# A change to a kernel

A Trainium2 kernel in raw Bass. Each change is traced through the code before it is run; then its result is given, and at the end why.

## The inputs

From the reference program:

~~~python
kernel_name = 'mk_hybrid_d1_jaxref_r8_850f54'
~~~

The reference program's inputs, by name, type and shape:

~~~text
L0_attn_a_x: float32 [2, 1024, 128]
L0_attn_a_norm_w: float32 [128]
L0_attn_a_in_w: float32 [512, 128]
L0_attn_a_in_b: float32 [512]
L0_attn_a_dwa_k: float32 [256, 1, 4]
L0_attn_a_dwa_b: float32 [256]
L0_attn_a_A: float32 [256, 16]
L0_attn_a_Bm: float32 [16, 256]
L0_attn_a_sym_k: float32 [256, 1, 9]
L0_attn_a_sym_b: float32 [256]
L0_attn_a_pw_w: float32 [256, 256]
L0_attn_a_pw_b: float32 [256]
L0_attn_a_ha_w: float32 [128, 256]
L0_attn_a_ha_b: float32 [128]
L0_attn_a_hb_w: float32 [128, 256]
L0_attn_a_hb_b: float32 [128]
L0_attn_a_fuse_w: float32 [256, 256]
L0_attn_a_fuse_b: float32 [256]
L0_attn_a_out_w: float32 [128, 256]
L0_attn_a_out_b: float32 [128]
L0_attn_b_qkv_w: float32 [384, 128]
L0_attn_b_qkv_b: float32 [384]
L0_attn_b_out_w: float32 [128, 128]
L0_attn_b_out_b: float32 [128]
L0_ffn_fast_b: float32 [16, 16]
L0_ffn_w_fc: float32 [512, 128]
L0_ffn_w_proj: float32 [128, 512]
L0_ffn_u: float32 [512, 16]
L0_ffn_v: float32 [16, 128]
L0_ffn_gate: float32 []
~~~

## The kernel

This version passes the check below. Parts that the changes do not touch are left out, as marked.

~~~python
import itertools
from contextlib import ExitStack
import concourse.bass as bass
from concourse import mybir
F32 = mybir.dt.float32
F32R = mybir.dt.float32r
ALU = mybir.AluOpType
ACT = mybir.ActivationFunctionType
AX = mybir.AxisListType
P = 128
B, L, D = 2, 1024, 128
NT = B * L // P
BT = L // P
CH = 512
NCH = B * L // CH
TC = CH // P
DI = 2 * D
KC = DI // P
DS = 16
DC = 4
KS = 9
PAD = 4
LP = L + 2 * PAD
HID = 512
KH = HID // P
RANK = 16
H, HD = 16, 8
QH = 4
GQ = H // QH
NQ = B * GQ
PARTS = 2
RJ = 2
HALF = 64
SHIFT_ROW = HALF - PARTS
NBUF = 3
NV = 2
VW = 32
VPAD = 16
VB = VPAD + VW
EPS_LN, EPS_RMS = 1e-5, 1e-6
SCALE = float(HD) ** -0.5
NI = 2 * NQ
NR = 3
NPB = 4
EBANKS = (0, 1, 3)
O_BANK = 2
MBANKS = ((4, 5), (6, 7))
HT = QH * TC
NU = NI * HT
LEAD = 8
TURN_MAX_AT = 2
TURN_O_AT = 2
COPY_O_AFTER = 2
HEADS = (2, 3, 0, 1)
LAST_HEAD = 1
LATE_HEADS = (2, 0, 3, 1)
LATE_EBANKS = (4, 5)
def has_units(hn, s):
    return HT * (hn + 1) + LEAD + 2 * s < NU
def heads(hn, s):
    return HEADS if has_units(hn, s) else LATE_HEADS
def plan():
    e, m = itertools.count(), itertools.count()
    exps, turned_max, units, turned_o = {}, {}, {}, {}
    for u in range(HT + LEAD):
        if u == HT + TURN_MAX_AT:
            turned_max[0] = next(e)
        units[u] = next(m)
    for hn in range(NI):
        for s in range(BT):
            u = HT * (hn + 1) + LEAD + 2 * s
            if u % HT == TURN_MAX_AT and hn + 1 < NI:
                turned_max[hn + 1] = next(e)
            if s == TURN_O_AT and hn % 2 == 0 and hn:
                turned_o[hn // 2 - 1] = next(m)
            for j in heads(hn, s):
                exps[hn, s, j] = next(e)
            if u < NU:
                units[u], units[u + 1] = next(m), next(m)
    turned_o[NQ - 1] = next(m)
    return exps, turned_max, units, turned_o
E_EXP, E_TURN_MAX, M_UNIT, M_TURN_O = plan()
E_LATE = E_EXP[NI - 2, (NU - HT * (NI - 1) - LEAD) // 2 + 1, LATE_HEADS[0]]
PROJECT_AT = (2, 3)
SHIFT = 16 * PARTS * 2
LOADS = 16 * 2 * PARTS * 2
LATE_LOADS = 16 * PARTS * 2
STORED = 16 * 2 * PARTS
IN_B, SYM_B, DWA_B, PW_B, HA_B, HB_B, FU_B, NORM, BQ, BK, SYM_X = 0, 4, 6, 8, 10, 11, 12, 14, 15, 16, 17
QD = P // 4
NVEC = SYM_X + 4
ROW_B = 2 * P + KC * DS
TURN_MIX, TURN_F1, TURN_QKV, TURN_F2 = (NCH * i for i in range(4))
TOK_MIX, TOK_F1, TOK_V, TOK_AO, TOK_F2 = [0, 1, 2, 3], [4, 5, 8, 9], [6, 7, 10, 11], [12, 13, 14, 15], [16, 17, 18, 19]
VAR0 = (0, 2, 2 + NCH, 2 + 2 * NCH)
WIDE_IN = 0
IN_ORDER = [(0, 2), (0, 3), (1, 2), (1, 3), (0, 0), (0, 1), (1, 0), (1, 1)]
WIDE_Y = WIDE_IN + 4 * NCH
WIDE_F1 = WIDE_Y + KC * NCH
WBX_READY, CB_READY, WP_READY = 16, 19, 21
Y_BANKS = (2, 3, 4, 5, 6, 0, 1, 7)
CONV_BANKS = (0, 1, 6, 7)
WIDE_QK = WIDE_F1 + KH * NCH
WIDE_F2 = WIDE_QK + 2 * NCH
def e_bank(slot):
    if slot < E_LATE:
        return EBANKS[slot % len(EBANKS)]
    at = (slot - E_LATE) % (len(EBANKS) + len(LATE_EBANKS))
    return EBANKS[(E_LATE + at) % len(EBANKS)] if at < len(EBANKS) else LATE_EBANKS[at - len(EBANKS)]
def m_banks(slot):
    return MBANKS[slot % 2]
def build(nc, ins, out):
    x_d, norm_w, in_w, in_b, dwa_k, dwa_b, A_d, Bm_d, sym_k, sym_b, pw_w, pw_b, ha_w, ha_b, hb_w, hb_b, \
        fuse_w, fuse_b, out_w, out_b, qkv_w, qkv_b, ao_w, ao_b, fb_d, wfc_d, wproj_d, u_d, v_d, gate_d = ins
    ctx = ExitStack()
    with ctx:
        def sb(name, shape, dt=F32):
            return ctx.enter_context(nc.sbuf_tensor(name, shape, dt))
        def sem(name):
            return ctx.enter_context(nc.semaphore(name))
# ... lines 121 to 142 left out
        ident = sb("ident", [P, P])
# ... lines 144 to 149 left out
        att_T = sb("att_T", [P, 4, P])
# ... lines 151 to 174 left out
        hT = sb("hT", [P, B * L])
# ... lines 176 to 186 left out
        v_tok = us[:, :, :].rearrange("p b l -> p (b l)")[:, 0:NT * H * HD].rearrange("p (i d) -> p i d", i=NT)
# ... lines 188 to 200 left out
        qk_s = [attn_f[:, 0:2 * PARTS * CH], gate_f[:, NR * CH:(NR + 2 * PARTS) * CH]]
        qk_s = [b.rearrange("p (w i c) -> p w i c", w=2, i=PARTS) for b in qk_s]
# ... lines 203 to 211 left out
        ps = [ctx.enter_context(nc.psum_tensor(f"ps{i}", [P, 2 * CH], F32)) for i in range(4)]
        def bank(i):
            return ps[i // 2][:, i % 2 * CH:(i % 2 + 1) * CH]
        def pair(i):
            return ps[i // 2][:, :]
        q_scr = nc.dram_tensor("q_scr", [PARTS, B, 2, 2 * GQ * HD, RJ, CH], F32, kind="Internal").ap()
        k_scr = nc.dram_tensor("k_scr", [PARTS, B, 2 * GQ * HD, RJ, 2, CH], F32, kind="Internal").ap()
# ... lines 219 to 229 left out
        turn_mm, turned = sem("turn_mm"), sem("turned")
        wide_mm, wide_read = sem("wide_mm"), sem("wide_read")
        tok_mm, tok_read = sem("tok_mm"), sem("tok_read")
        u_mm, u_read, conv_done, silu_done = sem("u_mm"), sem("u_read"), sem("conv_done"), sem("silu_done")
        taps_mm, taps_silu = sem("taps_mm"), sem("taps_silu")
        sq_ready = sem("sq_ready")
        part0_ready = sem("part0_ready")
        scr_done = [sem(f"scr_done{i}") for i in range(2)]
        qk_in = [sem(f"qk_in{r}") for r in range(NBUF)]
        q1_in = [sem(f"q1_in{r}") for r in range(NBUF)]
        shift_in, v4_ready = sem("shift_in"), sem("v4_ready")
        e_mm, e_read, pv_mm = sem("e_mm"), sem("e_read"), sem("pv_mm")
        o_copied = sem("o_copied")
        m_mm, m_read, nm_ready, shift_split = sem("m_mm"), sem("m_read"), sem("nm_ready"), sem("shift_split")
# ... lines 244 to 254 left out
        def _(sp):
            def load_x(c):
                sp.dma_start(x[:, TC * c:TC * c + TC, :], x_src[:, TC * c:TC * c + TC, :]).then_inc(s_x[c], 16)
            load_x(0)
            load_x(1)
            for dst, src in ((hb_n[:, :], hb_w), (ha_n[:, :], ha_w),
                             (fu_n[:, :, :], fuse_w.rearrange("(k p) c -> p k c", p=P))):
                sp.dma_start(dst, src).then_inc(s_w_fold, 16)
            load_x(2)
            load_x(3)
            for dst, src in ((ksym[:, :, :], sym_k.rearrange("(k p) o t -> p k (o t)", p=P)),
                             (a_n[:, :, :], A_d.rearrange("(k p) s -> p k s", p=P)),
                             (kdwa[:, :, :], dwa_k.rearrange("(k p) o t -> p k (o t)", p=P))):
                sp.dma_start(dst, src).then_inc(s_w_taps, 16)
            for dst, src in ((ow_n[:, :], out_w), (bm_n[:, :], Bm_d),
                             (pw_n[:, :, :], pw_w.rearrange("(k p) c -> p k c", p=P))):
                sp.dma_start(dst, src).then_inc(s_w_mix, 16)
            sp.dma_start(u_n[:, :, :], u_d.rearrange("(m p) r -> p m r", p=P)).then_inc(s_w_ffn, 16)
            sp.dma_start(v_n[:, :], v_d).then_inc(s_w_ffn, 16)
            sp.dma_start(fb_n[:, :], fb_d).then_inc(s_w_ffn, 16)
            sp.dma_start(gate_n[:, :], gate_d.broadcast_to([RANK, 1])).then_inc(s_w_ffn, 16)
            sp.dma_start(wfc_n[:, :, :], wfc_d.rearrange("(m p) d -> p m d", p=P)).then_inc(s_w_tern, 16)
            sp.dma_start(wpr_n[:, :], wproj_d).then_inc(s_w_tern, 16)
            def store_parts(c):
                b, half = divmod(c, 2)
                for w, scr in ((0, q_scr[:, b, half, :, :, :]), (1, k_scr[:, b, :, :, half, :])):
                    sp.wait_ge(wide_read, WIDE_QK + 2 * c + w + 1)
                    for i in range(PARTS):
                        sp.dma_start(scr[i, :, :, :].rearrange("x j t -> (x j) t"),
                                     qk_s[c % 2][:, w, i, :]).then_inc(scr_done[c % 2], 16)
            def load_k(n):
                b, g = divmod(n, GQ)
                for a in range(2):
                    rows = slice((a * GQ + g) * HD, (a * GQ + g + 1) * HD)
                    for i in range(PARTS):
                        at = a * HALF + i * PARTS * HD
                        src = k_scr[:, b, rows, :, :, :].rearrange("i d j h t -> d i (j h t)")
                        dst = kt[n % NBUF][at:at + PARTS * HD, :, :, :].bitcast(F32)
                        sp.dma_start(dst.rearrange("x j h t -> x (j h t)"), src).then_inc(qk_in[n % NBUF], 16)
            def load_q(n, half):
                b, g = divmod(n, GQ)
                landed = (qk_in, q1_in)[half][n % NBUF]
                for a in range(2):
                    rows = slice((a * GQ + g) * HD, (a * GQ + g + 1) * HD)
                    for i in range(PARTS):
                        at = a * HALF + i * PARTS * HD
                        src = q_scr[i, b, half, rows, :, :].rearrange("d j t -> d (j t)")
                        dst = qt[n % NBUF][at:at + PARTS * HD, half, :, :].bitcast(F32)
                        sp.dma_start(dst.rearrange("x j t -> x (j t)"),
                                     src.unsqueeze(1).broadcast_to([HD, PARTS, RJ * CH])).then_inc(landed, 16)
            def load_quad(n):
                load_k(n)
                load_q(n, 0)
                load_q(n, 1)
            def load_shift(hn):
                sp.wait_ge(shift_split, hn + 1)
                n, half = divmod(hn, 2)
                for a in range(2):
                    for i in range(PARTS):
                        at = a * HALF + SHIFT_ROW + i
                        dst = qt[n % NBUF][at:at + 1, half, :, :].bitcast(F32)
                        sp.dma_start(dst.rearrange("a j (k p) -> a (j k) p", p=P),
                                     nm_s[a * HT // 2:(a + 1) * HT // 2, i, :]).then_inc(shift_in, 16)
            sp.wait_ge(consts_ready, 2 * NBUF + 1)
            for r in range(NBUF):
                for a in range(2):
# ... lines 321 to 324 left out
            store_parts(1)
            sp.wait_ge(scr_done[0], STORED)
            load_q(0, 0)
            sp.wait_ge(scr_done[1], STORED)
            load_k(0)
            load_q(0, 1)
# ... lines 331 to 334 left out
            for n in range(NQ):
                if 1 <= n and n + 2 < NQ:
                    sp.wait_ge(e_mm, E_EXP[2 * n - 1, BT - 1, LAST_HEAD] + 1)
                    if n + 2 == GQ:
                        for i in range(2):
                            sp.wait_ge(scr_done[i], 2 * STORED)
                    load_quad(n + 2)
                load_shift(2 * n + 1)
# ... lines 343 to 346 left out
            for c in range(NCH):
                sp.wait_ge(tok_read, TOK_F2[c] + 1)
                sp.dma_start(out_dst[:, TC * c:TC * c + TC, :], x[:, TC * c:TC * c + TC, :]).then_inc(stored, 16)
            sp.wait_ge(stored, 16 * NCH)
        @block.gpsimd
        def _(pool):
# ... lines 353 to 373 left out
            for i in range(NT):
                pool.tensor_scalar(xr[:, i, :], x[:, i, :], xr_c[:, i:i + 1], small[:, 0, 6, i:i + 1],
                                   ALU.mult, ALU.add).then_inc(xr_step, 1)
            pool.wait_ge(s_w_att, 16 * 7)
            for i in range(NT):
                pool.wait_ge(xr_step, i + 1)
                pool.tensor_tensor(xr[:, i, :], xr[:, i, :], ob_bc[:, :], ALU.add).then_inc(xr_ready, 1)
            pool.wait_ge(setup_mm, 4)
            pool.memset(ones_home, 1.0).then_inc(consts_ready, 1)
# ... lines 383 to 393 left out
            def bias_rows(c):
                tiles = slice(TC * c, TC * (c + 1))
                pool.wait_ge(xn_ready, NCH * 2 + c + 1)
                pool.tensor_tensor(x[:, tiles, :], x[:, tiles, :],
                                   aob_bc[:, :].unsqueeze(1).broadcast_to([P, TC, D]), ALU.add).then_inc(ao_biased, 1)
            pool.wait_ge(tok_read, TOK_V[-1] + 1)
            def quad_v(n):
                b, g = divmod(n, GQ)
                if n >= NV:
                    pool.wait_ge(pv_mm, 2 * BT * (n - NV + 1))
                src = v_tok[:, b * BT:(b + 1) * BT, :].rearrange("p c (j g d) -> p g c j d", g=GQ, d=HD)
                pool.tensor_copy(v4[n % NV][:, :, :, VPAD:VPAD + HD], src[:, g, :, :, :]).then_inc(v4_ready, 1)
            def split_shift(hn):
                pool.wait_ge(nm_ready, hn + 1)
                pool.tensor_tensor(nm_s[:, 1, :], nm[:, :], nm_s[:, 0, :], ALU.subtract).then_inc(shift_split, 1)
            quad_v(0)
            quad_v(1)
# ... lines 411 to 420 left out
        def _(act):
# ... lines 422 to 427 left out
            act.dma_start(vec_n[SYM_X:SYM_X + 4, :].rearrange("r (c i) -> r c i", c=NCH), sym_x).then_inc(s_vec, 16)
            def root(f, lo, hi, k=0):
                act.activation(small[:, f, k + 1, lo:hi], small[:, f, k, lo:hi], ACT.Sqrt).then_inc(std_ready, 1)
            def turn_copy(i):
                c = i % NCH
                act.wait_ge(turn_mm, i + 1)
                act.activation(hT[:, c * CH:(c + 1) * CH], bank(i % 2), ACT.Copy).then_inc(turned, 1)
            def ev(k, dst, src, func=ACT.Copy, **kw):
                act.wait_ge(setup_mm, k)
                act.activation(dst, src, func, **kw).then_inc(setup_ev, 1)
            def flat(w):
                return w[:, :, :].rearrange("p m o -> p (m o)")
            def first_std(b):
                act.wait_ge(var_ready, b + 1)
                tiles = slice(BT * b, BT * (b + 1))
                act.activation(small[:, 0, 2:4, tiles], small[:, 0, 0:2, tiles], ACT.Sqrt).then_inc(std_ready, 1)
            def sent_in(b, at):
                q, m = IN_ORDER[at]
                i = WIDE_IN + b * len(IN_ORDER) + at
                act.wait_ge(wide_mm, i + 1)
                src, bias = bank(2 + i % 4), vcol[:, IN_B + m:IN_B + m + 1]
                if m < KC:
                    act.activation(gate[:, b, m, q * CH:(q + 1) * CH], src, ACT.Sigmoid,
                                   bias=bias).then_inc(wide_read, 1)
                else:
                    act.activation(val[:, b, m - KC, PAD + q * CH:PAD + (q + 1) * CH], src, ACT.Identity,
                                   bias=bias).then_inc(wide_read, 1)
            first_std(0)
            act.wait_ge(s_norm, 16)
# ... lines 457 to 472 left out
            def silu(b):
                act.wait_ge(conv_done, 2 * (b + 1))
                act.activation(acc[:, b, 0, :], acc[:, b, 0, :], ACT.Silu).then_inc(silu_done, 1)
# ... lines 476 to 497 left out
            act.wait_ge(u_mm, 1)
            act.activation(u_q, bank(2), ACT.Copy).then_inc(u_read, 1)
            ev(11, z_s[:, :], bank(4)[0:RANK, :], ACT.Identity, scale=gate_n[:, 0:1])
            ev(12, v2[:, :], bank(5)[:, 0:KC])
            act.wait_ge(setup_mm, 13)
            act.activation(wb_T[:, :], bank(6)[:, 0:DI], ACT.Copy)
            act.activation(g_T[:, :], bank(6)[:, DI:2 * DI], ACT.Copy).then_inc(setup_ev, 1)
            for i in range(2):
                act.wait_ge(setup_mm, 14)
                act.activation(wbx_T[:, 2 * i:2 * i + 2, :].rearrange("p r o -> p (r o)"), bank(i),
                               ACT.Copy).then_inc(setup_ev, 1)
            silu(1)
            ev(15, v3[:, :], bank(7)[:, 0:1], ACT.Identity, bias=vcol[:, HA_B:HA_B + 1])
# ... lines 511 to 515 left out
            ev(18, fc_T[:, :], bank(3))
            def stds(f, c):
                act.wait_ge(var_ready, VAR0[f] + c + 1)
                root(f, TC * c, TC * (c + 1))
            def first_parts(c):
                for w in range(2):
                    i = WIDE_QK + 2 * c + w
                    act.wait_ge(wide_mm, i + 1)
                    if c >= 2:
                        act.wait_ge(scr_done[c % 2], STORED * (c // 2))
                    act.activation(qk_s[c % 2][:, w, 0, :].bitcast(F32R), bank(2 + i % 4), ACT.Identity,
                                   bias=ob_T[:, ROW_B + BQ + w:ROW_B + BQ + w + 1]).then_inc(part0_ready, 1)
            def rectify(c, wide0, sq0):
                for m in range(KH):
                    i, n = wide0 + KH * c + m, KH * c + m
                    act.wait_ge(wide_mm, i + 1)
                    if sq0 + n >= NR:
                        act.wait_ge(sq_ready, sq0 + n - NR + 1)
                    act.activation(relu[:, n % NR, :], bank(2 + i % 4), ACT.Relu).then_inc(wide_read, 1)
            stds(1, 0)
            stds(1, 1)
            turn_copy(TURN_F1)
            stds(1, 2)
            turn_copy(TURN_F1 + 1)
            rectify(0, WIDE_F1, 0)
            turn_copy(TURN_F1 + 2)
            stds(1, 3)
            rectify(1, WIDE_F1, 0)
            turn_copy(TURN_F1 + 3)
            stds(2, 0)
            rectify(2, WIDE_F1, 0)
            turn_copy(TURN_QKV)
            stds(2, 1)
            rectify(3, WIDE_F1, 0)
            turn_copy(TURN_QKV + 1)
            first_parts(0)
            first_parts(1)
            stds(2, 2)
            turn_copy(TURN_QKV + 2)
            stds(2, 3)
            first_parts(2)
            turn_copy(TURN_QKV + 3)
            first_parts(3)
            def negate(hn):
                act.wait_ge(e_mm, E_TURN_MAX[hn] + 1)
                if hn:
                    act.wait_ge(shift_in, hn * SHIFT)
                src = bank(e_bank(E_TURN_MAX[hn]))[0:HT, 0:P]
                act.activation(nm[:, :], src, ACT.Copy, scale=-1.0)
                act.activation(nm_s[:, 0, :].bitcast(F32R), src, ACT.Copy, scale=-1.0).then_inc(e_read, 1)
                act.wait_ge(e_read, E_TURN_MAX[hn] + 1)
                act.sem_inc(nm_ready, 1)
            def copy_o(n):
                act.wait_ge(pv_mm, (n + 1) * 2 * BT)
                if n:
                    act.wait_ge(m_mm, M_TURN_O[n - 1] + 1)
                act.activation(o_sb[:, :], bank(O_BANK), ACT.Copy).then_inc(o_copied, 1)
            negate(0)
            for i in range(2):
# ... lines 575 to 602 left out
        def _(dve):
            steps = [0]
            def settled(ins):
                steps[0] += 1
                ins.then_inc(dve_step, 1)
                dve.wait_ge(dve_step, steps[0])
# ... lines 609 to 621 left out
            def chunk_stats(f, c):
                stats(f, TC * c, TC * (c + 1))
            def norm(f, c):
                lo, hi = TC * c, TC * (c + 1)
                dve.wait_ge(std_ready, VAR0[f] + c + 1)
                settled(dve.reciprocal(small[:, f, 2, lo:hi], small[:, f, 1, lo:hi]))
                settled(dve.scalar_tensor_tensor(out=small[:, f, 3, lo:hi], in0=mv[:, f, lo:hi, 0], scalar=-1.0,
                                                 in1=small[:, f, 2, lo:hi], op0=ALU.mult, op1=ALU.mult))
                for i in range(lo, hi):
                    ins = dve.tensor_scalar(h[:, i, :], x[:, i, :], small[:, f, 2, i:i + 1],
                                            small[:, f, 3, i:i + 1], ALU.mult, ALU.add)
                    if i == hi - 1:
                        ins.then_inc(xn_ready, 1)
            def x_stats(c):
                dve.wait_ge(s_x[c], 16)
                for i in range(TC * c, TC * (c + 1)):
                    dve.bn_stats(st[:, 0, i, :], x[:, i, :]).then_inc(dve_step, 1)
                steps[0] += TC
            def x_vars(b):
                lo, hi = BT * b, BT * (b + 1)
                dve.wait_ge(dve_step, steps[0])
                for i in range(lo, hi):
                    dve.bn_aggr(mv[:, 0, i, :], st[:, 0, i, :]).then_inc(dve_step, 1)
                steps[0] += BT
                dve.wait_ge(dve_step, steps[0])
                settled(dve.tensor_scalar(small[:, 0, 0, lo:hi], mv[:, 0, lo:hi, 1], EPS_LN, None, ALU.add))
                dve.scalar_tensor_tensor(out=small[:, 0, 1, lo:hi], in0=small[:, 0, 0, lo:hi], scalar=EPS_RMS,
                                         in1=mv[:, 0, lo:hi, 1], op0=ALU.mult, op1=ALU.add).then_inc(var_ready, 1)
            def x_coefs(b):
                lo, hi = BT * b, BT * (b + 1)
                dve.wait_ge(std_ready, b + 1)
                settled(dve.reciprocal(small[:, 0, 4:6, lo:hi], small[:, 0, 2:4, lo:hi]))
                settled(dve.scalar_tensor_tensor(out=small[:, 0, 7, lo:hi], in0=mv[:, 0, lo:hi, 0], scalar=-1.0,
                                                 in1=small[:, 0, 5, lo:hi], op0=ALU.mult, op1=ALU.mult))
            def x_norm(c):
                for i in range(TC * c, TC * (c + 1)):
                    ins = dve.tensor_scalar(h[:, i, :], x[:, i, :], small[:, 0, 5, i:i + 1],
                                            small[:, 0, 7, i:i + 1], ALU.mult, ALU.add)
                ins.then_inc(xn_ready, 1)
# ... lines 661 to 677 left out
            x_norm(3)
            dve.tensor_scalar(xr_c[:, :], small[:, 0, 4, :], 1.0, None, ALU.add).then_inc(xr_coef, 1)
            dve.scalar_tensor_tensor(out=small[:, 0, 6, :], in0=mv[:, 0, :, 0], scalar=-1.0,
                                     in1=small[:, 0, 4, :], op0=ALU.mult, op1=ALU.mult).then_inc(xr_coef, 1)
# ... lines 682 to 706 left out
            def gated(m):
                for c in range(NCH):
                    b, q = divmod(c, 2)
                    dve.wait_ge(wide_mm, WIDE_Y + NCH * m + c + 1)
                    dve.scalar_tensor_tensor(out=gate[:, b, m, q * CH:(q + 1) * CH], in0=bank(Y_BANKS[NCH * m + c]),
                                             scalar=cb[:, m:m + 1], in1=gate[:, b, m, q * CH:(q + 1) * CH],
                                             op0=ALU.add, op1=ALU.mult).then_inc(wide_read, 1)
            def mixed(c):
                dve.wait_ge(tok_mm, TOK_MIX[c] + 1)
                dve.wait_ge(xr_ready, TC * (c + 1))
                add_tokens(TOK_MIX, c, xr)
            def add_tokens(tok, c, base):
                tiles = slice(TC * c, TC * (c + 1))
                dve.tensor_tensor(x[:, tiles, :].rearrange("p i d -> p (i d)"), bank(6 + tok[c] % 2),
                                  base[:, tiles, :].rearrange("p i d -> p (i d)"), ALU.add).then_inc(tok_read, 1)
            dve.wait_ge(setup_ev, 4)
            for b in range(B):
                dve.wait_ge(wide_read, WIDE_IN + 8 * b + 4)
                conv(b, [(0, 0, CH), (0, CH, CH)])
            dve.wait_ge(s_w_tern, 16 * 2)
            wfc = wfc_n[:, :, :]
            dve.tensor_reduce(sc[:, 0, 0:KH], wfc, AX.X, ALU.add,
                              apply_absolute_value=True).then_inc(dve_step, 1)
            steps[0] += 1
            settled(dve.tensor_reduce(sc[:, 0, KH:KH + 1], wpr_n[:, :], AX.X, ALU.add, apply_absolute_value=True))
            dve.tensor_scalar(sc[:, 1, 0:KH], sc[:, 0, 0:KH], 1.0 / D, 1e-5, ALU.mult, ALU.max).then_inc(dve_step, 1)
            steps[0] += 1
            settled(dve.tensor_scalar(sc[:, 1, KH:KH + 1], sc[:, 0, KH:KH + 1], 1.0 / HID, 1e-5, ALU.mult, ALU.max))
# ... lines 735 to 747 left out
            dve.tensor_tensor(tern_fc[:, :, :].rearrange("p m d -> p (m d)"),
                              tern_fc[:, :, :].rearrange("p m d -> p (m d)"), tern_lo[:, :],
                              ALU.subtract).then_inc(tern_ready, 1)
            dve.tensor_tensor(tern_pr[:, :], tern_pr[:, :], tern_pl[:, :], ALU.subtract).then_inc(tern_ready, 1)
            dve.wait_ge(setup_ev, CB_READY)
            gated(0)
            gated(1)
            def squares(c, wide0, tok):
                for m in range(KH):
                    i = wide0 + KH * c + m
                    dve.wait_ge(wide_read, i + 1)
                    if c >= 2 and m == 0:
                        dve.wait_ge(tok_mm, tok[c - 2] + 1)
                    r = relu[:, (KH * c + m) % NR, :]
                    dve.tensor_tensor(r2_buf[:, c % 2, m, :], r, r, ALU.mult).then_inc(sq_ready, 1)
            def take_tokens(tok, c):
                dve.wait_ge(tok_mm, tok[c] + 1)
                add_tokens(tok, c, x)
            def qkv_out(c):
                tiles = slice(TC * c, TC * (c + 1))
                for w in range(2):
                    i = WIDE_QK + 2 * c + w
                    dve.wait_ge(part0_ready, 2 * c + w + 1)
                    dve.scalar_tensor_tensor(out=qk_s[c % 2][:, w, 1, :].bitcast(F32R), in0=bank(2 + i % 4),
                                             scalar=ob_T[:, ROW_B + BQ + w:ROW_B + BQ + w + 1], in1=qk_s[c % 2][:, w, 0, :],
                                             op0=ALU.add, op1=ALU.subtract).then_inc(wide_read, 1)
                dve.wait_ge(tok_mm, TOK_V[c] + 1)
                dve.tensor_tensor(v_tok[:, tiles, :], bank(6 + TOK_V[c] % 2).rearrange("p (i d) -> p i d", d=D),
                                  bv_bc[:, :].unsqueeze(1).broadcast_to([P, TC, D]), ALU.add).then_inc(tok_read, 1)
            def mix_stats(c):
                dve.wait_ge(tok_read, TOK_MIX[c] + 1)
                chunk_stats(1, c)
            mixed(0)
            mix_stats(0)
# ... lines 782 to 784 left out
            mixed(2)
            norm(1, 1)
            mix_stats(2)
            mixed(3)
            norm(1, 2)
            mix_stats(3)
            squares(0, WIDE_F1, TOK_F1)
            norm(1, 3)
            for c in range(NCH):
                if c + 1 < NCH:
                    squares(c + 1, WIDE_F1, TOK_F1)
                if c == 2:
                    qkv_out(0)
                    qkv_out(1)
                take_tokens(TOK_F1, c)
                dve.wait_ge(tok_read, TOK_F1[c] + 1)
                chunk_stats(2, c)
                norm(2, c)
            qkv_out(2)
            qkv_out(3)
            def unit_max(u):
                item, x = divmod(u, HT)
                c, jj, a = x // 4, x // 2 % 2, x % 2
                lo, _ = m_banks(M_UNIT[u])
                if x == 0 and item >= 2:
                    dve.wait_ge(e_mm, E_TURN_MAX[item - 2] + 1)
                dve.wait_ge(m_mm, M_UNIT[u] + 1)
                at = (2 * a + jj) * TC + c
                dve.tensor_reduce(mx[:, item % 2, at:at + 1], pair(lo), AX.X, ALU.max).then_inc(m_read, 1)
            def norm_o(n):
                dve.wait_ge(m_mm, M_TURN_O[n] + 1)
                o = bank(m_banks(M_TURN_O[n])[0]).rearrange("p (c j f w) -> p c j f w", c=TC, j=QH, f=2)
                dve.reciprocal(o_rc[:, :, :, :], o[:, :, :, :, HD]).then_inc(rc_ready, 1)
                dve.wait_ge(rc_ready, n + 1)
                dst = attn[:, n, :, :].rearrange("p d (j c) -> p c j d", j=QH)
                for f in range(2):
                    ins = dve.tensor_tensor(dst[:, TC * f:TC * (f + 1), :, :], o[:, :, :, f, 0:HD],
                                            o_rc[:, :, :, f].unsqueeze(3).broadcast_to([P, TC, QH, HD]), ALU.mult)
                ins.then_inc(m_read, 1)
            def flatten(c, quads):
                b, q = divmod(c, 2)
                dst = h[:, TC * c:TC * (c + 1), :].rearrange("p d (j g w) -> p g d j w", j=QH, g=GQ)
                for g in quads:
                    src = attn[:, GQ * b + g, TC * q:TC * (q + 1), :].rearrange("p d (j w) -> p d j w", j=QH)
                    dve.tensor_copy(dst[:, g, :, :, :], src).then_inc(attn_flat, 1)
            def projected(c):
                dve.wait_ge(ao_biased, c + 1)
                take_tokens(TOK_AO, c)
                dve.wait_ge(tok_read, TOK_AO[c] + 1)
                chunk_stats(3, c)
            for u in range(NU):
                n, at = divmod(u, 2 * HT)
                if at == 2 * HT - TURN_O_AT * 2 and n:
                    norm_o(n - 1)
                unit_max(u)
            dve.wait_ge(m_read, M_TURN_O[NQ - 2] + 1)
            for c, quads in ((0, range(GQ)), (1, range(GQ)), (2, range(GQ - 1)), (3, range(GQ - 1))):
# ... lines 842 to 860 left out
        def _(pe):
# ... lines 862 to 875 left out
                    mm = pe.transpose(bank(3)[:, at:at + P], fu_n[:, o, a * P:(a + 1) * P], ident[:, :])
            mm.then_inc(setup_mm, 1)
            def turn(i, src):
                if i >= 2:
                    pe.wait_ge(turned, i - 1)
                for t in range(TC):
                    mm = pe.transpose(bank(i % 2)[:, t * P:(t + 1) * P], src(t), ident[:, :])
                mm.then_inc(turn_mm, 1)
            def turn_h(f, i):
                c = i % NCH
                pe.wait_ge(xn_ready, f * NCH + c + 1)
                turn(i, lambda t: h[:, TC * c + t, :])
            def wide(i, pairs):
                if i >= 4:
                    pe.wait_ge(wide_read, i - 3)
                for k, (w, a) in enumerate(pairs):
                    mm = pe.matmul(bank(2 + i % 4), w, a, start=(k == 0), stop=(k == len(pairs) - 1))
                mm.then_inc(wide_mm, 1)
            def tokens(i, pairs):
                if i >= 2:
                    pe.wait_ge(tok_read, i - 1)
                for t in range(TC):
                    group = pairs(t)
                    for k, (a, w) in enumerate(group):
                        mm = pe.matmul(bank(6 + i % 2)[:, t * P:(t + 1) * P], a, w,
                                       start=(k == 0), stop=(k == len(group) - 1))
                mm.then_inc(tok_mm, 1)
            def sym_taps():
                for j in range(KS):
                    for r in range(4):
                        rows = slice(QD * r, QD * (r + 1))
                        for c in range(NCH):
                            b, q = divmod(c, 2)
                            mm = pe.matmul(bank(CONV_BANKS[r])[QD * c:QD * (c + 1), :], diag[rows, j, :],
                                           val[rows, b, KC - 1, q * CH + j:q * CH + j + CH],
                                           start=(j == 0), stop=(j == KS - 1), tile_position=(QD * r, QD * c))
                mm.then_inc(taps_mm, 1)
            def causal(k):
                for t in range(DC):
                    for c in range(NCH):
                        b, q = divmod(c, 2)
                        at = PAD - 1 + t + q * CH
                        mm = pe.matmul(bank(2)[QD * c:QD * (c + 1), :], ua[:, k, QD * t:QD * (t + 1)],
                                       val[:, b, k, at:at + CH], start=(k == 0 and t == 0),
                                       stop=(k == KC - 1 and t == DC - 1), tile_position=(0, QD * c))
                if k == KC - 1:
                    mm.then_inc(u_mm, 1)
            def y_mm(m):
# ... lines 924 to 937 left out
                for r in range(4):
                    for c in range(NCH):
# ... lines 940 to 942 left out
                        if r == 3:
                            mm.then_inc(wide_mm, 1)
            for b in range(B):
                for q in range(2):
# ... lines 947 to 949 left out
                if b == 0:
                    pe.wait_ge(s_vec, 16 * 11)
                    pe.transpose(bank(7)[:, 0:NVEC], vec_n[:, :], ident[0:NVEC, 0:NVEC]).then_inc(setup_mm, 1)
                    pe.wait_ge(setup_ev, 3)
                for at, (q, m) in enumerate(IN_ORDER):
                    c = 2 * b + q
                    pe.wait_ge(turned, TURN_MIX + c + 1)
                    wide(WIDE_IN + b * len(IN_ORDER) + at, [(in_T[:, m, :], hT[:, c * CH:(c + 1) * CH])])
            pe.wait_ge(turned, TURN_MIX + NCH)
            pe.wait_ge(wide_read, WIDE_IN + 8 + 4)
            pe.wait_ge(diag_ready, 1)
            pe.wait_ge(pads_ready, 4)
            sym_taps()
            pe.wait_ge(wide_read, WIDE_IN + 8 * B)
            pe.wait_ge(s_w_mix, 16 * 3)
            for k in range(KC):
# ... lines 966 to 997 left out
            pe.wait_ge(setup_ev, 11)
            pe.matmul(bank(4)[0:RANK, :], fb_n[:, :], u_T[:, :], start=True, stop=True).then_inc(setup_mm, 1)
            for k in range(KC):
                mm = pe.matmul(bank(5)[:, k:k + 1], bm_n[:, k * P:(k + 1) * P], v1[:, :], start=True, stop=True)
            mm.then_inc(setup_mm, 1)
            pe.wait_ge(taps_silu, 4)
            pe.matmul(bank(6)[:, 0:DI], xy[:, 0:P], fu_T[:, 1, :], start=True, stop=True)
            pe.matmul(bank(6)[:, DI:2 * DI], y1rep[:, :], fu_T[:, 0, :], start=True, stop=True).then_inc(setup_mm, 1)
            for r in range(4):
                mm = pe.matmul(bank(r // 2)[:, r % 2 * DI:(r % 2 + 1) * DI], xy_x[:, r, :, :].rearrange("p c i -> p (c i)"),
# ... lines 1008 to 1022 left out
            pe.wait_ge(tern_ready, 2)
            pe.wait_ge(wide_read, WIDE_Y + 1)
            for m in range(KH):
                mm = pe.transpose(bank(2)[:, m * P:(m + 1) * P], tern_pr[:, m * P:(m + 1) * P], ident[:, :])
            mm.then_inc(setup_mm, 1)
            pe.wait_ge(wide_read, WIDE_Y + 2)
            pe.matmul(bank(3), v_n[:, :], z_s[:, :], start=True, stop=False)
            for m in range(KH):
# ... lines 1031 to 1033 left out
            for c in range(NCH):
                b, q = divmod(c, 2)
                pe.wait_ge(wide_read, WIDE_Y + NCH + (NCH if c else 1))
                tokens(TOK_MIX[c],
                       lambda t: [(gate[:, b, k, q * CH + t * P:q * CH + (t + 1) * P], ob_T[:, k * P:(k + 1) * P])
                                  for k in range(KC)])
            turn_h(1, TURN_F1)
            def fc(c, turn0, wide0):
                pe.wait_ge(turned, turn0 + c + 1)
                for m in range(KH):
                    wide(wide0 + KH * c + m, [(fc_T[:, m * P:(m + 1) * P], hT[:, c * CH:(c + 1) * CH])])
            def proj(c, sq0, tok):
                pe.wait_ge(sq_ready, sq0 + KH * (c + 1))
                tokens(tok[c], lambda t: [(r2_buf[:, c % 2, m, t * P:(t + 1) * P], wp_T[:, m, :])
                                            for m in range(KH)])
            def qk(c):
                pe.wait_ge(turned, TURN_QKV + c + 1)
                for w in range(2):
                    wide(WIDE_QK + 2 * c + w, [(att_T[:, w, :], hT[:, c * CH:(c + 1) * CH])])
            def v(c):
                tokens(TOK_V[c], lambda t: [(hT[:, c * CH + t * P:c * CH + (t + 1) * P], att_T[:, 2, :])])
            pe.wait_ge(setup_ev, WP_READY)
            fc(0, TURN_F1, WIDE_F1)
            turn_h(1, TURN_F1 + 1)
            turn_h(1, TURN_F1 + 2)
            fc(1, TURN_F1, WIDE_F1)
            proj(0, 0, TOK_F1)
            turn_h(1, TURN_F1 + 3)
            fc(2, TURN_F1, WIDE_F1)
            proj(1, 0, TOK_F1)
            turn_h(2, TURN_QKV)
            fc(3, TURN_F1, WIDE_F1)
            turn_h(2, TURN_QKV + 1)
            qk(0)
            v(0)
            qk(1)
            v(1)
            proj(2, 0, TOK_F1)
            proj(3, 0, TOK_F1)
            turn_h(2, TURN_QKV + 2)
            qk(2)
            v(2)
            turn_h(2, TURN_QKV + 3)
            qk(3)
            v(3)
            def max_unit(u):
                slot = M_UNIT[u]
                if u % (2 * HT) == 0:
                    pe.wait_ge(qk_in[u // (2 * HT) % NBUF], loads(u // (2 * HT)))
                if u % (2 * HT) == HT:
                    pe.wait_ge(q1_in[u // (2 * HT) % NBUF], (u // (2 * HT) // NBUF + 1) * LATE_LOADS)
                if slot >= len(MBANKS):
                    pe.wait_ge(m_read, slot - 1)
            def max_mm(u, keys):
                (n, half), x = divmod(u // HT, 2), u % HT
                c, jj, a = x // 4, x // 2 % 2, x % 2
                rows, r = slice(a * HALF, a * HALF + SHIFT_ROW), n % NBUF
                mm = pe.matmul(bank(m_banks(M_UNIT[u])[keys]), qt[r][rows, half, jj, c * P:(c + 1) * P],
                               kt[r][rows, jj, keys, :], start=True, stop=True)
                if keys:
                    mm.then_inc(m_mm, 1)
            def e_free(slot):
                late, narrow = slot - E_LATE, len(EBANKS)
                if narrow <= late < narrow + len(LATE_EBANKS):
                    pe.wait_ge(m_read, M_UNIT[NU - 1] + 1)
                elif slot >= narrow:
                    pe.wait_ge(e_read, slot - (narrow if late < narrow else narrow + len(LATE_EBANKS)) + 1)
            def exp_mm(hn, s, j):
                (n, half), slot = divmod(hn, 2), E_EXP[hn, s, j]
                a, jj = divmod(j, 2)
                rows, r = slice(a * HALF, (a + 1) * HALF), n % NBUF
                e_free(slot)
                pe.matmul(bank(e_bank(slot)), kt[r][rows, jj, s // TC, s % TC * P:(s % TC + 1) * P],
                          qt[r][rows, half, jj, :], start=True, stop=True).then_inc(e_mm, 1)
            def turn_max(hn):
                slot = E_TURN_MAX[hn]
                pe.wait_ge(m_read, M_UNIT[HT * hn + HT - 1] + 1)
                e_free(slot)
                pe.transpose(bank(e_bank(slot))[0:HT, 0:P], mx[:, hn % 2, :], ident[:, :]).then_inc(e_mm, 1)
            def turn_o(n):
                slot = M_TURN_O[n]
                pe.wait_ge(o_copied, n + 1)
                pe.wait_ge(m_read, slot - 1)
                for t in range(TC):
                    mm = pe.transpose(bank(m_banks(slot)[0])[:, t * P:(t + 1) * P], o_sb[:, t * P:(t + 1) * P],
                                      ident[:, :])
                mm.then_inc(m_mm, 1)
# ... lines 1121 to 1131 left out
                for j in range(QH):
                    mm = pe.matmul(bank(O_BANK)[VW * j:VW * (j + 1), cols], v4[n % NV][:, s, j, lo:lo + VW],
                                   pexp[step % NPB][:, j, cols], start=first and lo_q == 0, stop=last and hi_q == CH,
                                   tile_position=(0, VW * j))
                if hi_q == CH:
                    mm.then_inc(pv_mm, 1)
            def loads(n):
                return (n // NBUF + 1) * LOADS + 32
            def project(c):
                pe.wait_ge(attn_flat, (GQ, 2 * GQ, 4 * GQ - 1, 4 * GQ)[c])
                tokens(TOK_AO[c], lambda t: [(h[:, TC * c + t, :], att_T[:, 3, :])])
            pe.wait_ge(turned, TURN_QKV + NCH)
            pe.wait_ge(wide_read, WIDE_QK + 2 * NCH)
            pe.wait_ge(tok_read, TOK_V[-1] + 1)
            for u in range(HT + LEAD):
                if u == HT + TURN_MAX_AT:
                    turn_max(0)
                max_unit(u)
                max_mm(u, 0)
                max_mm(u, 1)
            for hn in range(NI):
                n, half = divmod(hn, 2)
                pe.wait_ge(shift_in, (hn + 1) * SHIFT)
                for s in range(BT):
                    step, u = hn * BT + s, HT * (hn + 1) + LEAD + 2 * s
                    if u % HT == TURN_MAX_AT and hn + 1 < NI:
# ... lines 1158 to 1160 left out
                    if hn == NI - 1 and s in PROJECT_AT:
                        pe.wait_ge(m_read, M_UNIT[NU - 1] + 1)
                        project(PROJECT_AT.index(s))
                    if not has_units(hn, s):
# ... lines 1165 to 1176 left out
            pv(NI * BT - 1, 0, CH)
            pe.wait_ge(tok_read, TOK_AO[1] + 1)
            turn_o(NQ - 1)
            project(2)
# ... lines 1181 to 1190 left out
_INS = ['L0_attn_a_x', 'L0_attn_a_norm_w', 'L0_attn_a_in_w', 'L0_attn_a_in_b', 'L0_attn_a_dwa_k', 'L0_attn_a_dwa_b',
# ... lines 1192 to 1196 left out
def kernel(**inputs):
# ... lines 1198 to 1202 left out
    for name in _INS:
# ... lines 1204 to 1207 left out
        args.append(nc.dram_tensor(f"in_{name}", a.shape, mybir.dt.from_np(a.dtype), kind="ExternalInput").ap())
    out = nc.dram_tensor("out", (B, L, D), F32, kind="ExternalOutput").ap()
# ... lines 1210 to 1213 left out
~~~

## The check

Each version is built for the chip and then run in the instruction-level simulator with its race detector on. The run must end, and the outputs must be finite and agree with the reference within bounds. A version can fail by a data race, a semaphore race, a deadlock, NaN or inf, wrong values, a read of memory that it has not written, or a refusal by the build. The simulator fills memory that was never written with NaN and refuses most reads of bytes that still belong to an earlier tile. The race detector takes semaphore waits and drains, with what follows from them, as order. Queue order serves between TensorE's matmuls and transposes, except in the row-tile case below; on another engine it does not order a compute instruction's write after an earlier compute instruction's read, whatever the distance. It also counts as data races, when nothing orders them, two engines on one PSUM bank and 32-partition quadrant, reads included; two matmuls from different row tiles of one tiling mode into one bank and quadrant; and two Pool instructions in which different Q7 cores both read or both write the same 16 partitions, the cores being counted from each operand's start partition. A wait on an engine's compute instruction covers its earlier compute instructions. Most reads of SBUF or PSUM bytes last written under another tensor's name are refused, padding included.

## Change 1, to the kernel above

~~~diff
--- before.py
+++ after.py
@@ -81,6 +81,7 @@
     return exps, turned_max, units, turned_o
 E_EXP, E_TURN_MAX, M_UNIT, M_TURN_O = plan()
 E_LATE = E_EXP[NI - 2, (NU - HT * (NI - 1) - LEAD) // 2 + 1, LATE_HEADS[0]]
+AMONG = 4
 PROJECT_AT = (2, 3)
 SHIFT = 16 * PARTS * 2
 LOADS = 16 * 2 * PARTS * 2
@@ -100,8 +101,8 @@
 WBX_READY, CB_READY, WP_READY = 16, 19, 21
 Y_BANKS = (2, 3, 4, 5, 6, 0, 1, 7)
 CONV_BANKS = (0, 1, 6, 7)
-WIDE_QK = WIDE_F1 + KH * NCH
-WIDE_F2 = WIDE_QK + 2 * NCH
+WIDE_F2 = WIDE_F1 + KH * NCH
+QK_BANKS = ((2, 3), (4, 5), (2, 3), (2, 3))
 def e_bank(slot):
     if slot < E_LATE:
         return EBANKS[slot % len(EBANKS)]
@@ -109,6 +110,10 @@
     return EBANKS[(E_LATE + at) % len(EBANKS)] if at < len(EBANKS) else LATE_EBANKS[at - len(EBANKS)]
 def m_banks(slot):
     return MBANKS[slot % 2]
+def turn_bank(i):
+    return 0 if i == TURN_QKV + NCH - 1 else i % 2
+def tok_bank(i):
+    return 1 if i in (TOK_F1[3], TOK_V[2], TOK_V[3]) else 6 + i % 2
 def build(nc, ins, out):
     x_d, norm_w, in_w, in_b, dwa_k, dwa_b, A_d, Bm_d, sym_k, sym_b, pw_w, pw_b, ha_w, ha_b, hb_w, hb_b, \
         fuse_w, fuse_b, out_w, out_b, qkv_w, qkv_b, ao_w, ao_b, fb_d, wfc_d, wproj_d, u_d, v_d, gate_d = ins
@@ -234,6 +239,7 @@
         taps_mm, taps_silu = sem("taps_mm"), sem("taps_silu")
         sq_ready = sem("sq_ready")
         part0_ready = sem("part0_ready")
+        qk_mm, qk_read = sem("qk_mm"), sem("qk_read")
         scr_done = [sem(f"scr_done{i}") for i in range(2)]
         qk_in = [sem(f"qk_in{r}") for r in range(NBUF)]
         q1_in = [sem(f"q1_in{r}") for r in range(NBUF)]
@@ -278,7 +284,7 @@
             def store_parts(c):
                 b, half = divmod(c, 2)
                 for w, scr in ((0, q_scr[:, b, half, :, :, :]), (1, k_scr[:, b, :, :, half, :])):
-                    sp.wait_ge(wide_read, WIDE_QK + 2 * c + w + 1)
+                    sp.wait_ge(qk_read, 2 * c + w + 1)
                     for i in range(PARTS):
                         sp.dma_start(scr[i, :, :, :].rearrange("x j t -> (x j) t"),
                                      qk_s[c % 2][:, w, i, :]).then_inc(scr_done[c % 2], 16)
@@ -431,7 +437,7 @@
             def turn_copy(i):
                 c = i % NCH
                 act.wait_ge(turn_mm, i + 1)
-                act.activation(hT[:, c * CH:(c + 1) * CH], bank(i % 2), ACT.Copy).then_inc(turned, 1)
+                act.activation(hT[:, c * CH:(c + 1) * CH], bank(turn_bank(i)), ACT.Copy).then_inc(turned, 1)
             def ev(k, dst, src, func=ACT.Copy, **kw):
                 act.wait_ge(setup_mm, k)
                 act.activation(dst, src, func, **kw).then_inc(setup_ev, 1)
@@ -519,11 +525,10 @@
                 root(f, TC * c, TC * (c + 1))
             def first_parts(c):
                 for w in range(2):
-                    i = WIDE_QK + 2 * c + w
-                    act.wait_ge(wide_mm, i + 1)
+                    act.wait_ge(qk_mm, 2 * c + w + 1)
                     if c >= 2:
                         act.wait_ge(scr_done[c % 2], STORED * (c // 2))
-                    act.activation(qk_s[c % 2][:, w, 0, :].bitcast(F32R), bank(2 + i % 4), ACT.Identity,
+                    act.activation(qk_s[c % 2][:, w, 0, :].bitcast(F32R), bank(QK_BANKS[c][w]), ACT.Identity,
                                    bias=ob_T[:, ROW_B + BQ + w:ROW_B + BQ + w + 1]).then_inc(part0_ready, 1)
             def rectify(c, wide0, sq0):
                 for m in range(KH):
@@ -538,18 +543,18 @@
             stds(1, 2)
             turn_copy(TURN_F1 + 1)
             rectify(0, WIDE_F1, 0)
-            turn_copy(TURN_F1 + 2)
             stds(1, 3)
             rectify(1, WIDE_F1, 0)
+            turn_copy(TURN_F1 + 2)
             turn_copy(TURN_F1 + 3)
             stds(2, 0)
             rectify(2, WIDE_F1, 0)
+            stds(2, 1)
             turn_copy(TURN_QKV)
-            stds(2, 1)
-            rectify(3, WIDE_F1, 0)
             turn_copy(TURN_QKV + 1)
             first_parts(0)
             first_parts(1)
+            rectify(3, WIDE_F1, 0)
             stds(2, 2)
             turn_copy(TURN_QKV + 2)
             stds(2, 3)
@@ -717,7 +722,7 @@
                 add_tokens(TOK_MIX, c, xr)
             def add_tokens(tok, c, base):
                 tiles = slice(TC * c, TC * (c + 1))
-                dve.tensor_tensor(x[:, tiles, :].rearrange("p i d -> p (i d)"), bank(6 + tok[c] % 2),
+                dve.tensor_tensor(x[:, tiles, :].rearrange("p i d -> p (i d)"), bank(tok_bank(tok[c])),
                                   base[:, tiles, :].rearrange("p i d -> p (i d)"), ALU.add).then_inc(tok_read, 1)
             dve.wait_ge(setup_ev, 4)
             for b in range(B):
@@ -766,13 +771,12 @@
             def qkv_out(c):
                 tiles = slice(TC * c, TC * (c + 1))
                 for w in range(2):
-                    i = WIDE_QK + 2 * c + w
                     dve.wait_ge(part0_ready, 2 * c + w + 1)
-                    dve.scalar_tensor_tensor(out=qk_s[c % 2][:, w, 1, :].bitcast(F32R), in0=bank(2 + i % 4),
+                    dve.scalar_tensor_tensor(out=qk_s[c % 2][:, w, 1, :].bitcast(F32R), in0=bank(QK_BANKS[c][w]),
                                              scalar=ob_T[:, ROW_B + BQ + w:ROW_B + BQ + w + 1], in1=qk_s[c % 2][:, w, 0, :],
-                                             op0=ALU.add, op1=ALU.subtract).then_inc(wide_read, 1)
+                                             op0=ALU.add, op1=ALU.subtract).then_inc(qk_read, 1)
                 dve.wait_ge(tok_mm, TOK_V[c] + 1)
-                dve.tensor_tensor(v_tok[:, tiles, :], bank(6 + TOK_V[c] % 2).rearrange("p (i d) -> p i d", d=D),
+                dve.tensor_tensor(v_tok[:, tiles, :], bank(tok_bank(TOK_V[c])).rearrange("p (i d) -> p i d", d=D),
                                   bv_bc[:, :].unsqueeze(1).broadcast_to([P, TC, D]), ALU.add).then_inc(tok_read, 1)
             def mix_stats(c):
                 dve.wait_ge(tok_read, TOK_MIX[c] + 1)
@@ -788,20 +792,6 @@
             mixed(3)
             norm(1, 2)
             mix_stats(3)
-            squares(0, WIDE_F1, TOK_F1)
-            norm(1, 3)
-            for c in range(NCH):
-                if c + 1 < NCH:
-                    squares(c + 1, WIDE_F1, TOK_F1)
-                if c == 2:
-                    qkv_out(0)
-                    qkv_out(1)
-                take_tokens(TOK_F1, c)
-                dve.wait_ge(tok_read, TOK_F1[c] + 1)
-                chunk_stats(2, c)
-                norm(2, c)
-            qkv_out(2)
-            qkv_out(3)
             def unit_max(u):
                 item, x = divmod(u, HT)
                 c, jj, a = x // 4, x // 2 % 2, x % 2
@@ -832,7 +822,29 @@
                 take_tokens(TOK_AO, c)
                 dve.wait_ge(tok_read, TOK_AO[c] + 1)
                 chunk_stats(3, c)
-            for u in range(NU):
+            def take_normed(c):
+                take_tokens(TOK_F1, c)
+                dve.wait_ge(tok_read, TOK_F1[c] + 1)
+                chunk_stats(2, c)
+                norm(2, c)
+            squares(0, WIDE_F1, TOK_F1)
+            norm(1, 3)
+            squares(1, WIDE_F1, TOK_F1)
+            take_normed(0)
+            take_normed(1)
+            squares(2, WIDE_F1, TOK_F1)
+            qkv_out(0)
+            qkv_out(1)
+            squares(3, WIDE_F1, TOK_F1)
+            take_normed(2)
+            unit_max(0)
+            take_normed(3)
+            unit_max(1)
+            qkv_out(2)
+            unit_max(2)
+            unit_max(3)
+            qkv_out(3)
+            for u in range(AMONG, NU):
                 n, at = divmod(u, 2 * HT)
                 if at == 2 * HT - TURN_O_AT * 2 and n:
                     norm_o(n - 1)
@@ -879,7 +891,7 @@
                 if i >= 2:
                     pe.wait_ge(turned, i - 1)
                 for t in range(TC):
-                    mm = pe.transpose(bank(i % 2)[:, t * P:(t + 1) * P], src(t), ident[:, :])
+                    mm = pe.transpose(bank(turn_bank(i))[:, t * P:(t + 1) * P], src(t), ident[:, :])
                 mm.then_inc(turn_mm, 1)
             def turn_h(f, i):
                 c = i % NCH
@@ -893,11 +905,11 @@
                 mm.then_inc(wide_mm, 1)
             def tokens(i, pairs):
                 if i >= 2:
-                    pe.wait_ge(tok_read, i - 1)
+                    pe.wait_ge(tok_read, i if tok_bank(i) == tok_bank(i - 1) else i - 1)
                 for t in range(TC):
                     group = pairs(t)
                     for k, (a, w) in enumerate(group):
-                        mm = pe.matmul(bank(6 + i % 2)[:, t * P:(t + 1) * P], a, w,
+                        mm = pe.matmul(bank(tok_bank(i))[:, t * P:(t + 1) * P], a, w,
                                        start=(k == 0), stop=(k == len(group) - 1))
                 mm.then_inc(tok_mm, 1)
             def sym_taps():
@@ -1048,34 +1060,15 @@
                                             for m in range(KH)])
             def qk(c):
                 pe.wait_ge(turned, TURN_QKV + c + 1)
+                pe.wait_ge(wide_read, WIDE_F1 + KH * (3 if c < 2 else 4))
+                if c == 3:
+                    pe.wait_ge(qk_read, 2 * c)
                 for w in range(2):
-                    wide(WIDE_QK + 2 * c + w, [(att_T[:, w, :], hT[:, c * CH:(c + 1) * CH])])
+                    pe.matmul(bank(QK_BANKS[c][w]), att_T[:, w, :], hT[:, c * CH:(c + 1) * CH],
+                              start=True, stop=True).then_inc(qk_mm, 1)
             def v(c):
                 tokens(TOK_V[c], lambda t: [(hT[:, c * CH + t * P:c * CH + (t + 1) * P], att_T[:, 2, :])])
             pe.wait_ge(setup_ev, WP_READY)
-            fc(0, TURN_F1, WIDE_F1)
-            turn_h(1, TURN_F1 + 1)
-            turn_h(1, TURN_F1 + 2)
-            fc(1, TURN_F1, WIDE_F1)
-            proj(0, 0, TOK_F1)
-            turn_h(1, TURN_F1 + 3)
-            fc(2, TURN_F1, WIDE_F1)
-            proj(1, 0, TOK_F1)
-            turn_h(2, TURN_QKV)
-            fc(3, TURN_F1, WIDE_F1)
-            turn_h(2, TURN_QKV + 1)
-            qk(0)
-            v(0)
-            qk(1)
-            v(1)
-            proj(2, 0, TOK_F1)
-            proj(3, 0, TOK_F1)
-            turn_h(2, TURN_QKV + 2)
-            qk(2)
-            v(2)
-            turn_h(2, TURN_QKV + 3)
-            qk(3)
-            v(3)
             def max_unit(u):
                 slot = M_UNIT[u]
                 if u % (2 * HT) == 0:
@@ -1092,6 +1085,41 @@
                                kt[r][rows, jj, keys, :], start=True, stop=True)
                 if keys:
                     mm.then_inc(m_mm, 1)
+            def unit(u):
+                max_unit(u)
+                max_mm(u, 0)
+                max_mm(u, 1)
+            def loads(n):
+                return (n // NBUF + 1) * LOADS + 32
+            fc(0, TURN_F1, WIDE_F1)
+            turn_h(1, TURN_F1 + 1)
+            fc(1, TURN_F1, WIDE_F1)
+            turn_h(1, TURN_F1 + 2)
+            turn_h(1, TURN_F1 + 3)
+            proj(0, 0, TOK_F1)
+            proj(1, 0, TOK_F1)
+            fc(2, TURN_F1, WIDE_F1)
+            turn_h(2, TURN_QKV)
+            turn_h(2, TURN_QKV + 1)
+            qk(0)
+            qk(1)
+            v(0)
+            v(1)
+            pe.wait_ge(qk_read, 4)
+            fc(3, TURN_F1, WIDE_F1)
+            proj(2, 0, TOK_F1)
+            proj(3, 0, TOK_F1)
+            turn_h(2, TURN_QKV + 2)
+            pe.wait_ge(tok_read, TOK_F1[2] + 1)
+            unit(0)
+            unit(1)
+            qk(2)
+            v(2)
+            unit(2)
+            turn_h(2, TURN_QKV + 3)
+            unit(3)
+            qk(3)
+            v(3)
             def e_free(slot):
                 late, narrow = slot - E_LATE, len(EBANKS)
                 if narrow <= late < narrow + len(LATE_EBANKS):
@@ -1135,20 +1163,15 @@
                                    tile_position=(0, VW * j))
                 if hi_q == CH:
                     mm.then_inc(pv_mm, 1)
-            def loads(n):
-                return (n // NBUF + 1) * LOADS + 32
             def project(c):
                 pe.wait_ge(attn_flat, (GQ, 2 * GQ, 4 * GQ - 1, 4 * GQ)[c])
                 tokens(TOK_AO[c], lambda t: [(h[:, TC * c + t, :], att_T[:, 3, :])])
-            pe.wait_ge(turned, TURN_QKV + NCH)
-            pe.wait_ge(wide_read, WIDE_QK + 2 * NCH)
-            pe.wait_ge(tok_read, TOK_V[-1] + 1)
-            for u in range(HT + LEAD):
+            for u in range(AMONG, HT + LEAD):
                 if u == HT + TURN_MAX_AT:
+                    pe.wait_ge(qk_read, 2 * NCH)
+                    pe.wait_ge(tok_read, TOK_V[-1] + 1)
                     turn_max(0)
-                max_unit(u)
-                max_mm(u, 0)
-                max_mm(u, 1)
+                unit(u)
             for hn in range(NI):
                 n, half = divmod(hn, 2)
                 pe.wait_ge(shift_in, (hn + 1) * SHIFT)
~~~

### Trace

1. The hunks in order.
- Constants: `AMONG = 4`; `WIDE_QK` goes, so `WIDE_F2` = `WIDE_F1 + 16`; `QK_BANKS`.
- `turn_bank`: turn 11 (`TURN_QKV+3`) moves from bank 1 to bank 0. `tok_bank`: tokens 9, 10 and 11 move to bank 1.
- Semaphores `qk_mm`, `qk_read` replace the wide counts for q/k, in SP, ACT, DVE and PE.
- ACT: `turn_copy`, `first_parts` and the order of copies against `rectify`.
- DVE: banks in `add_tokens` and `qkv_out`; `take_normed`; four `unit_max` calls mixed in.
- PE: `turn`, `tokens` wait, `qk`, `unit`, new order; the waits before the units are moved to `turn_max(0)`.

2. Wide numbering. WIDE_IN=0, WIDE_Y=16, WIDE_F1=16+8=24, WIDE_F2=40. F2 fc runs in left-out lines with `wide(40+...)`: it waits `wide_read >= i-3`, so 37 for i=40, which the 40 F1 reads satisfy. Bank `2 + 40 % 4` = 2. Formerly WIDE_QK was 40 and WIDE_F2 48; both are 0 mod 4. `wide` no longer waits on qk bank reads, but F2 follows PE's wait `qk_read >= 2 * NCH` before `turn_max(0)`.

3. PE order: fc(0) uses wide 24..27, banks 2,3,4,5 (24%4=0). So m maps to bank 2+m in every chunk. turn 5 goes to bank 1, fc(1), turn 6 to bank 0 and turn 7 to bank 1. TURN_F1=4, so turn 4 is bank 0. `turn(i)` waits `turned >= i-1`, which is the copy of turn i-2. Turn 11 in bank 0 needs the copy of turn 10, i.e. turned 11, if turn 10 is also in bank 0. Turn 10 is `TURN_QKV+2`, bank 0. `turn(11)` waits `turned >= 10`, which covers turns 0..9 only. Does anything between order the write of bank 0 after the copy of turn 10? `qk(2)` runs before turn 11 on PE and waits `turned >= TURN_QKV+2+1` = 11. That is the copy of turn 10. Closed.

4. Bank 1 for tokens 9, 10, 11. Token indices: TOK_F1=[4,5,8,9], TOK_V=[6,7,10,11]. PE token order: proj(0)=4 bank 6, proj(1)=5 bank 7, v(0)=6 bank 6, v(1)=7 bank 7, proj(2)=8 bank 6, proj(3)=9 bank 1, v(2)=10 bank 1, v(3)=11 bank 1. Token 9 writes bank 1: the earlier user is turn 9 (bank 1), whose copy is turned 10. `qk(1)` waited `turned >= 10`. Closed. Turn 10 is bank 0, turn 11 bank 0, so no later `TURN_QKV` turn in bank 1. Token 10 waits tok_read >= 10 because banks of 10 and 9 agree; that is token 9's read. Token 11 waits 11. Token 12 (TOK_AO[0]): bank 6, `tok_bank(12)`=6 ≠ 1, waits 11: banks 6/7 were last used by units, and `project` is preceded by `m_read >= M_UNIT[NU-1]+1`. Token 9's own wait is 8, tokens 0..7. Token 8: waits tok_read >= 7, token 6 in bank 6. Closed.

5. DVE order of tok_read. take_normed(0)=4, (1)=5, qkv_out(0)=6, qkv_out(1)=7, take_normed(2)=8, unit_max(0), take_normed(3)=9, unit_max(1), qkv_out(2)=10, qkv_out(3)=11. The order is in index order, so the counts mean the right tokens.

6. Units. M_UNIT[0..3]=0..3 from `plan`; HT = 4*4 = 16; banks (4,5),(6,7),(4,5),(6,7). unit(0) writes banks 4,5; earlier users are fc(3) wide 38,39 (banks 4,5) and qk(1). Their readers: ACT `rectify(3)` reads 4,5 with `wide_read` 39, 40. Before unit(0), PE waits: turn 10 waits turned >= 9; `tok_read >= TOK_F1[2]+1`=9. proj(3) waited `sq_ready >= 16`, and `squares(3)` waits `wide_read >= i+1` up to 40. So all relu reads are done. qk(1) bank 4,5 reads: `qk_read >= 4`. Closed. unit(1) writes 6,7: token 8 bank 6 read by tok_read 9 (explicit wait), token 7 bank 7 read: 8. Closed. unit(2) waits `m_read >= 1`, unit(3) `m_read >= 2`.

7. Does a unit's data exist that early? unit(0) waits `qk_in[0] >= loads(0)` = 128+32 = 160. LOADS = 16*2*2*2 = 128: `load_k` gives 4 DMAs, 64, `load_q(n,0)` 64; total 128. The 32 is the constants. SP: store_parts(0) and (1), then load_q(0,0), load_k(0). `k_scr` in `load_k(0)` needs b=0 chunks 0 and 1, both halves, from scr_done[0] and [1]. Chunks 0,1 are produced by qk(0), qk(1), before. The units 0..3 have x=0..3, c=0, half 0; max_mm uses qt half 0 and kt all keys of b 0. No dependence on chunks 2, 3. The SP lines left out at 321-324 contain store_parts(0) presumably, and 331-334 others; they stay unchanged.

8. Deadlock check through SP, as question: can `scr_done` depend on something after unit(0)? store_parts waits qk_read 1..4, by qkv_out(0),(1). DVE reaches those after squares(2); squares(2) needs wide_read 36 by ACT.ACT reaches 36 at the end of `rectify(2)`. Written out by slot: `rectify(c)` waits `sq_ready >= sq0 + n - NR + 1` = n-2 with NR=3. For c=2, n=8,9,10,11 wait for 6, 7, 8 and 9. DVE's counts: `squares(0)` gives 4, `squares(1)` gives 8, and 9 comes only from m=0 of `squares(2)`.

9. DVE's new order is `squares(1)`, `take_normed(0)`, `take_normed(1)`, `squares(2)`. What must `take_normed(1)` have? `take_tokens` needs `tok_mm` 6, from proj(1), which PE issues before fc(2) and which needs `sq_ready` 8: met. `chunk_stats(2, 1)` needs nothing further in the printed lines (`stats` itself is left out). Then `norm(2, 1)` does `dve.wait_ge(std_ready, VAR0[f] + c + 1)` = 6+1+1 = 8.

10. Count `std_ready`. `first_std` for the two batches gives 2; `x_coefs` waits `b + 1`, in agreement. `stds(1,0..3)` gives 6, `stds(2,0)` 7, `stds(2,1)` 8. The printed ACT order after the change is `stds(2, 0)`, `rectify(2, WIDE_F1, 0)`, `stds(2, 1)`. So 8 comes only after all four slots of `rectify(2)`.

11. The cycle. ACT at `rectify(2)`, m=3 waits `sq_ready >= 9`. The ninth increment is in `squares(2)`, behind `norm(2, 1)` on DVE. `norm(2, 1)` waits `std_ready >= 8`, which is `stds(2, 1)`, behind `rectify(2)` on ACT. Each engine runs its own stream in order (the Trainium skill gives every engine its own instruction stream, and strict FIFO for ScalarE and VectorE), and a wait blocks what follows it.

12. Can either wait be met otherwise? `sq_ready` is incremented only in `squares` in the printed lines; the count 9 cannot come from F2's squares, which follow later in program order. `std_ready` comes only from `first_std` and `root`, and hidden extra increments would contradict the `VAR0` bases on which the earlier norms rest. In the old order, `squares(c + 1)` with c=1 ran before `take_tokens(TOK_F1, 1)`, so the ninth square preceded `norm(2, 1)`: no cycle there.

13. Does something fail earlier? Up to that point: fc(1) waits turned 6, copied before `rectify(0)`; turn 7 waits `norm(1, 3)`, whose `stds(1, 3)` precedes `rectify(1)`, and slot n=7 of `rectify(1)` needs `sq_ready` 5, from `squares(1)` after `norm(1, 3)`: met. fc(2) waits turned 7, and `rectify(1)` precedes that copy. Banks used so far are the old ones: turns 4 to 7 alternate 0 and 1, tokens 4 and 5 stay in 6 and 7. No new access there is unordered.

14. Forecast: ACT and DVE block each other at the fourth slot of `rectify(2)` and in `norm(2, 1)`, on every schedule. PE then waits in turn 9's `xn_ready`, and no output is stored. The later bank moves found sound in steps 3 to 6 are never reached. The run should hang.

Verdict before the run: it deadlocks (chance of passing: 3 in 100).

### Result

The version deadlocked.

~~~text
DeadlockException: Deadlock detected!
simulate(): machine quiescent with 31 timeline(s) still parked — deadlock:
  core 0 I-2345: parked on SemWait { wait: SyncWait { sync_type: semaphore, id: 129, ant_name: Some("std_ready"), wait_mode: sem_ge_imm, wait_value: Some(8), wait_reg: None }, receive_overhead_ns: 7 }
  core 0 I-3685: parked on SemWait { wait: SyncWait { sync_type: semaphore, id: 130, ant_name: Some("xn_ready"), wait_mode: sem_ge_imm, wait_value: Some(10), wait_reg: None }, receive_overhead_ns: 12 }
  core 0 I-383: parked on SemWait { wait: SyncWait { sync_type: semaphore, id: 138, ant_name: Some("tok_read"), wait_mode: sem_ge_imm, wait_value: Some(12), wait_reg: None }, receive_overhead_ns: 35 }
[cut]
~~~

## Trying a fix

Steps 10 and 11 found this: the cut message's `std_ready` 8 is DVE's wait in `norm(2, 1)`, and `xn_ready` 10 is PE's for turn 9. A repair must give ACT's `stds(2, 1)` before `rectify(2, WIDE_F1, 0)`, which keeps the new DVE order.

~~~diff
--- before.py
+++ after.py
@@ -549,6 +549,6 @@
             turn_copy(TURN_F1 + 3)
             stds(2, 0)
+            stds(2, 1)
             rectify(2, WIDE_F1, 0)
-            stds(2, 1)
             turn_copy(TURN_QKV)
             turn_copy(TURN_QKV + 1)
~~~

`stds(2, 1)` waits for statistics that need only `proj(1)` and `sq_ready` 8, both available before `rectify(2)`. Then `norm(2, 1)` passes, and `squares(2)` supplies count 9. Followed onward, `rectify(3)` needs `sq_ready` 13 from `squares(3)`, which follows `qkv_out(1)`: no cycle. The remaining risk is the part that the hang hid: earlier units, bank 1 for tokens, and buffers whose layout is left out. The printed waits there appear to suffice. Chance of passing: 85 in 100.

The patched version passed the check.

The pass confirms the cycle, and the patch cures it: only ACT's order changes. Given up is any overlap of `rectify(2)` with the wait for chunk 1's variance. Running `squares(2)` before `take_normed(1)` on DVE would also break the cycle, so "must" is too strong. "need only `proj(1)` and `sq_ready` 8" is too narrow: `norm(2, 0)` stands ahead and needs `stds(2, 0)`, which still comes first. The patched version was not run on a chip.

## Why change 1 failed

The deciding rule is in the code: a wait holds what follows it in its engine's stream, so a count never arrives when its increment is queued behind a wait that itself needs work held back by the wait for that count. The Trainium skill gives each engine its own stream, so a chip would hang too (not run). Before the change, the loop ran `squares(c + 1, ...)` with c = 1 before `take_tokens(TOK_F1, 1)`, so the root behind `rectify(2)` was harmless.

The trace in hindsight. The forecast was right. Steps 8 to 11 decided it, and step 14 also placed PE at turn 9. Step 1 is loose: of the three waits before the units, the diff moves the one on `tok_read`, puts `qk_read` in place of `wide_read`, and drops the one on `turned`, which `qk(3)` covers. Step 2 is wrong in "the 40 F1 reads": F1 has 16, and 40 is the count of all wide reads up to its end, so the wait for 37 is met all the same. Step 7 took `store_parts(0)` as standing in left-out lines, step 9 took `stats`, which is left out, to add no wait, and step 12 relied on the increments in the printed lines. The patched version keeps the bank and unit changes of steps 3 to 6, so the simulator accepts those closures once the deadlock is gone.

To carry over. When work is reordered on two or more engines that wait on each other through counted semaphores, list for each moved wait the increment that meets it, and check that nothing ahead of that increment on its own engine needs work now queued behind the wait.
